# A change to a kernel

A Trainium2 kernel in Tile for eight cores. Each change is traced through the code before it is run; then its result is given, and at the end why.

## The inputs

From the reference program:

~~~python
kernel_name = 'mk_conv_preact_d2_conv_nhwc512_r2_5e03ec'
_drawn_inputs = setup_float32
def setup_float32(seed: int=0):
    np.random.seed(seed)
    _w = jnp.asarray
    def _rec_inputs():
        import jax
        import jax.numpy as jnp
        _gk = jax.random.key(0)
        x = -0.0003929 + 0.9999 * jax.random.normal(jax.random.fold_in(_gk, 1), (8, 32, 32, 256), jnp.float32)
        return x
    x = _rec_inputs()
    def _L0_conv_setup():
        import jax, jax.numpy as jnp
        import numpy as np
        DIM = 256
        NUM_HEADS = 8
        B, NW, W = (8, 32, 32)
        key = jax.random.key(0)
        k1, k2, k3 = jax.random.split(key, 3)
        x = jax.random.normal(k1, (B, NW, W, DIM), dtype=jnp.float32)
        w_qkv = jax.random.normal(k2, (DIM, 3 * DIM), dtype=jnp.float32) * DIM ** (-0.5)
        w_proj = jax.random.normal(k3, (DIM, DIM), dtype=jnp.float32) * DIM ** (-0.5)
        b_proj = jnp.zeros((DIM,), dtype=jnp.float32)
        return {'x': x, 'w_qkv': w_qkv, 'w_proj': w_proj, 'b_proj': b_proj}
    _L0_conv_all = _L0_conv_setup()
    _L0_conv_in = {k: v for k, v in _L0_conv_all.items() if k in ('w_qkv', 'w_proj', 'b_proj')}
    del _L0_conv_all
    def _L1_conv_setup():
        import jax, jax.numpy as jnp
        import numpy as np
        key = jax.random.key(0)
        k1, k2, k3, k4, k5 = jax.random.split(key, 5)
        B, H, W, C = (4, 32, 32, 256)
        ratio = 8
        d = C // ratio
        x = jax.random.normal(k1, (B, H, W, C), dtype=jnp.float32)
        Wq = jax.random.normal(k2, (C, d), dtype=jnp.float32) * np.sqrt(2.0 / C)
        Wk = jax.random.normal(k3, (C, d), dtype=jnp.float32) * np.sqrt(2.0 / C)
        Wv = jax.random.normal(k4, (C, C), dtype=jnp.float32) * np.sqrt(2.0 / C)
        gamma = jax.random.normal(k5, (1,), dtype=jnp.float32)
        return {'x': x, 'Wq': Wq, 'Wk': Wk, 'Wv': Wv, 'gamma': gamma}
    _L1_conv_all = _L1_conv_setup()
    _L1_conv_in = {k: v for k, v in _L1_conv_all.items() if k in ('Wq', 'Wk', 'Wv', 'gamma')}
    del _L1_conv_all
    return {'x': x, 'L0_conv_w_qkv': _L0_conv_in['w_qkv'], 'L0_conv_w_proj': _L0_conv_in['w_proj'], 'L0_conv_b_proj': _L0_conv_in['b_proj'], 'L1_conv_Wq': _L1_conv_in['Wq'], 'L1_conv_Wk': _L1_conv_in['Wk'], 'L1_conv_Wv': _L1_conv_in['Wv'], 'L1_conv_gamma': _L1_conv_in['gamma']}
def setup_float32(seed=0):
    import zlib
    import numpy as np
    out = dict(_drawn_inputs(seed))
    spreads = {'L0_conv_b_proj': (0.0, 0.1)}
    factors = {}
    for name, (base, spread) in spreads.items():
        noise = np.random.default_rng([zlib.crc32(name.encode()), seed]).standard_normal(out[name].shape)
        drawn = base * np.exp(spread * noise) if base else spread * noise
        out[name] = jnp.asarray(drawn.astype(out[name].dtype))
    for name, factor in factors.items():
        out[name] = (out[name] * factor).astype(out[name].dtype)
    return out
def setup_inputs():
    return {k: jnp.asarray(v).astype(jnp.bfloat16) for k, v in setup_float32(0).items()}
~~~

## The kernel

This version passes the check below.

~~~python
import ml_dtypes
import numpy as np
from concourse import mybir
import concourse.bass as bass
from concourse.libnrt import PhysicalAddress, get_dma_mask_from_physical, logical_to_physical_core_id
BF = mybir.dt.bfloat16
F32 = mybir.dt.float32
U32 = mybir.dt.uint32
ALU = mybir.AluOpType
ACTF = mybir.ActivationFunctionType
AX = mybir.AxisListType
ENG = mybir.EngineType
ALLCORES = ("core_a", "core_b", "hbm")
def input_shard_spec():
    return {"x": (ALLCORES, None, None, None)}
def _consts():
    eye = np.eye(128, dtype=np.float32)
    blk32 = np.kron(np.eye(4), np.ones((32, 32))).astype(np.float32)
    eyex = np.repeat(np.tile(np.eye(32, dtype=np.float32), (4, 1)), 16, axis=1)
    cb = np.concatenate([eye, blk32, eyex], axis=1).astype(ml_dtypes.bfloat16)
    grp = np.kron(np.eye(16), np.ones((8, 8))).astype(np.float32) / (8 * 1024.0)
    e2 = np.zeros((128, 1), np.float32)
    e2[32] = e2[96] = 1.0
    mask = np.kron(np.eye(4), np.ones((32, 1))).astype(np.float32)
    cf = np.concatenate([grp, e2, mask], axis=1).astype(np.float32)
    return cb, cf
def kernel(tc, ins, outs):
    nc = tc.nc
    x, out = ins["x"], outs[0]
    T, C, H = 8, 256, 4
    SCALE = 32 ** -0.5
    xv = x.rearrange("b h w c -> (b h w) c").rearrange("(t p) c -> p t c", p=128)
    ov = out.rearrange("b h w c -> b (h w) c").rearrange("b (t p) c -> p b t c", p=128)
    cb, cf = _consts()
    cb_d = nc.inline_tensor(cb, name="const_bf")
    cf_d = nc.inline_tensor(cf, name="const_f32")
    with tc.sbuf_pool(name="sb", bufs=1) as sb, tc.sbuf_pool(name="wk", bufs=3) as wk, \
            tc.manual_schedule(engines={ENG.PE}):
        x_sb = sb.tile([128, T, C], BF, name="x_sb")
        wqkv = sb.tile([128, 2, 768], BF, name="wqkv")
        wpr = sb.tile([128, 8, 256], BF, name="wpr")
        wq1 = sb.tile([128, 2, 2, 64], BF, name="wq1")
        wk1 = sb.tile([128, 2, 2, 64], BF, name="wk1")
        wv1 = sb.tile([128, 2, 256], BF, name="wv1")
        cbt = sb.tile([128, 768], BF, name="cbt")
        cft = sb.tile([128, 133], F32, name="cft")
        b_bc = sb.tile([128, 256], BF, name="b_bc")
        gam = sb.tile([128, 1], BF, name="gam")
        gamf = sb.tile([128, 1], F32, name="gamf")
        ident, bones, eyex = cbt[:, 0:128], cbt[:, 128:256], cbt[:, 256:768]
        grpm, e2c, hmask = cft[:, 0:128], cft[:, 128:129], cft[:, 129:133]
        warm = sb.tile([128, 512], BF, name="warm")
        ones1 = sb.tile([128, 1], BF, name="ones1")
        vbd = [sb.tile([128, 16, 128, 2], BF, name=f"vbd{i}") for i in range(2)]
        kbd = [sb.tile([128, 32, 4, 32], BF, name=f"kbd{i}") for i in range(2)]
        v1 = sb.tile([128, T, 257], BF, name="v1")
        x1 = sb.tile([128, T, 2, 129], BF, name="x1")
        xb = sb.tile([128, T, C], F32, name="xb")
        nc.sync.dma_start(out=x_sb[:, 0:4], in_=xv[:, 0:4])
        nc.scalar.dma_start(out=x_sb[:, 4:8], in_=xv[:, 4:8])
        nc.sync.dma_start(out=cbt[:, 0:128], in_=cb_d[:, 0:128])
        nc.scalar.dma_start(out=cft[:], in_=cf_d[:, :])
        nc.sync.dma_start(out=wqkv[:], in_=ins["L0_conv_w_qkv"].rearrange("(k p) d -> p k d", p=128))
        nc.scalar.preload_act_table_set("natural_log_exp_and_others")
        nc.vector.memset(warm[:].bitcast(U32), 0)
        nc.vector.memset(ones1[:], 1.0)
        nc.gpsimd.memset(wq1[:].bitcast(U32), 0)
        nc.gpsimd.memset(wk1[:].bitcast(U32), 0)
        for i in range(2):
            nc.gpsimd.memset(vbd[i][:].bitcast(U32), 0)
        nc.gpsimd.memset(v1[:, :, 256:257], 1.0)
        nc.gpsimd.memset(x1[:, :, :, 128:129], 1.0)
        nc.sync.dma_start(out=cbt[:, 128:768], in_=cb_d[:, 128:768])
        nc.sync.dma_start(out=b_bc[:], in_=ins["L0_conv_b_proj"][:].unsqueeze(0).broadcast_to([128, 256]))
        for h in range(H):
            nc.sync.dma_start(out=wpr[32 * h:32 * h + 32], in_=ins["L0_conv_w_proj"].rearrange("(q d) c -> d q c", d=32))
        nc.sync.dma_start(out=wv1[:], in_=ins["L1_conv_Wv"].rearrange("(k p) d -> p k d", p=128))
        for r in range(2):
            nc.sync.dma_start(out=wq1[:, :, r, 0:32], in_=ins["L1_conv_Wq"].rearrange("(k p) d -> p k d", p=128))
            nc.sync.dma_start(out=wk1[:, :, r, 0:32], in_=ins["L1_conv_Wk"].rearrange("(k p) d -> p k d", p=128))
        nc.sync.dma_start(out=gam[:], in_=ins["L1_conv_gamma"][:].unsqueeze(0).broadcast_to([128, 1]))
        for t in (0, 1, 4, 5):
            nc.gpsimd.tensor_tensor(out=xb[:, t], in0=x_sb[:, t], in1=b_bc[:], op=ALU.add)
        nc.gpsimd.tensor_copy(gamf[:], gam[:])
        def heat(wps, n):
            for i in range(n):
                nc.tensor.matmul(wps[:], lhsT=warm[:, 0:128], rhs=warm[:], start=True, stop=True)
        def gn_stats(g, pool, tag, fill):
            st = sb.tile([128, 4], F32, name=f"st{tag}")
            nc.vector.tensor_scalar(out=st[:, 0:2], in0=g[:, :, 128], scalar1=-1.0, scalar2=None, op0=ALU.mult)
            for ck in range(2):
                junk = wk.tile([128, 128], BF, name="junk")
                nc.vector.scalar_tensor_tensor(out=junk[:], in0=g[:, ck, 0:128], scalar=1.0, in1=ident, op0=ALU.mult,
                                               op1=ALU.mult, accum_out=st[:, 2 + ck:3 + ck])
            fill(0)
            pg = pool.tile([128, 4], F32, name="pg", tag="ps")
            nc.tensor.matmul(pg[:], lhsT=grpm, rhs=st[:], start=True, stop=True)
            fill(1)
            nm = sb.tile([128, 2], F32, name=f"nm{tag}")
            nc.vector.tensor_copy(nm[:], pg[:, 0:2])
            m2 = sb.tile([128, 2], F32, name=f"m2{tag}")
            nc.vector.tensor_tensor(out=m2[:], in0=nm[:], in1=nm[:], op=ALU.mult)
            var = sb.tile([128, 2], F32, name=f"var{tag}")
            nc.vector.scalar_tensor_tensor(out=var[:], in0=pg[:, 2:4], scalar=1e-5, in1=m2[:], op0=ALU.add, op1=ALU.subtract)
            lnv = sb.tile([128, 2], F32, name=f"lnv{tag}")
            nc.scalar.activation(out=lnv[:], in_=var[:], func=ACTF.Ln)
            rstd = sb.tile([128, 2], F32, name=f"rstd{tag}")
            nc.scalar.activation(out=rstd[:], in_=lnv[:], func=ACTF.Exp, scale=-0.5)
            nb = sb.tile([128, 1], F32, name=f"nb{tag}")
            nc.scalar.activation(out=nb[:], in_=nm[:, 1:2], func=ACTF.Copy, scale=rstd[:, 1:2])
            return rstd, nm, nb
        def norm_evac(hT, psT, stats):
            rstd, nm, nb = stats
            for ck, hf, e in ((0, 0, "v"), (1, 0, "a"), (0, 1, "v"), (1, 1, "v")):
                sl = slice(hf * 512, hf * 512 + 512)
                if e == "v":
                    nc.vector.tensor_scalar(out=hT[:, ck, sl], in0=psT[ck][hf][:], scalar1=nm[:, ck:ck + 1],
                                            scalar2=rstd[:, ck:ck + 1], op0=ALU.add, op1=ALU.mult)
                else:
                    nc.scalar.activation(out=hT[:, ck, sl], in_=psT[ck][hf][:], func=ACTF.Identity, scale=rstd[:, ck:ck + 1], bias=nb[:])
        hT = sb.tile([128, 2, 1024], BF, name="hT")
        kT = sb.tile([128, 2, 1024], BF, name="kT")
        vT = [sb.tile([128, 16, 32, 2], BF, name=f"vT{i}") for i in range(2)]
        vX = [sb.tile([128, 16, 32, 2], BF, name=f"vX{i}") for i in range(2)]
        qT = sb.tile([128, 2, 1024], BF, name="qT")
        oT = [sb.tile([128, 8, 2, 16, 4], BF, name=f"oT{i}") for i in range(2)]
        h1T = sb.tile([128, 2, 1024], BF, name="h1T")
        q_aug = sb.tile([128, 1024], BF, name="q_aug")
        kS = sb.tile([128, 1024], BF, name="kS")
        with tc.psum_pool(name="psA", bufs=8, reuse_waits="tile") as ps:
            wps = ps.tile([128, 512], F32, name="wps", tag="ps")
            heat(wps, 6)
            g0 = ps.tile([128, 2, 129], F32, name="g0", tag="ps")
            xps = [[ps.tile([128, 512], BF, name=f"xT{ck}{hf}", tag="ps") for hf in range(2)] for ck in range(2)]
            for t in range(T):
                for ck in range(2):
                    blk = x_sb[:, t, ck * 128:ck * 128 + 128]
                    nc.tensor.matmul(g0[:, ck, 0:128], lhsT=blk, rhs=blk, start=(t == 0 and ck == 0), stop=(t == T - 1), skip_group_check=True)
                    nc.tensor.matmul(g0[:, ck, 128:129], lhsT=blk, rhs=ones1[:], start=False, stop=(t == T - 1), skip_group_check=True)
            def fill0(k):
                for t in range(T):
                    nc.tensor.transpose(xps[k][t // 4][:, t % 4 * 128:t % 4 * 128 + 128], x_sb[:, t, k * 128:k * 128 + 128], ident)
                if k:
                    heat(wps, 5)
            norm_evac(hT, xps, gn_stats(g0, ps, "a", fill0))
            def proj(base, hg, hf):
                p = ps.tile([128, 512], F32, name="pq", tag="ps")
                for ck in range(2):
                    nc.tensor.matmul(p[:], lhsT=wqkv[:, ck, base + hg * 128:base + hg * 128 + 128],
                                     rhs=hT[:, ck, hf * 512:hf * 512 + 512], start=(ck == 0), stop=(ck == 1))
                return p
            def evac(o, i, e):
                if e == "a":
                    nc.scalar.copy(out=o, in_=i)
                else:
                    nc.vector.tensor_copy(o, i)
            def v_unit(hg, hf, e):
                p = proj(512, hg, hf)
                evac(vT[hg][:, hf * 8:hf * 8 + 8].rearrange("p w k v -> p w v k"),
                     p[:].rearrange("p (w v k) -> p w v k", v=2, k=32), e)
            def v_block(hg):
                nc.vector.transpose(out=vX[hg][:].rearrange("p w k v -> p (w k v)").bitcast(F32),
                                    in_=vT[hg][:].rearrange("p w k v -> p (w k v)").bitcast(F32))
                for h in range(H):
                    nc.sync.dma_start(out=vbd[hg][32 * h:32 * h + 32, :, 32 * h:32 * h + 32, :], in_=vX[hg][32 * h:32 * h + 32])
            def k_unit(hg, hf, e):
                evac(kT[:, hg, hf * 512:hf * 512 + 512], proj(256, hg, hf)[:], e)
            def q_unit(hg, hf, e):
                evac(qT[:, hg, hf * 512:hf * 512 + 512], proj(0, hg, hf)[:], e)
            def k_mask(hg, w0, nw):
                kk = kT[:, hg, w0 * 32:(w0 + nw) * 32].rearrange("p (w k) -> p w k", k=32)
                for h in range(H):
                    nc.vector.tensor_scalar(out=kbd[hg][:, w0:w0 + nw, h], in0=kk, scalar1=hmask[:, h:h + 1], scalar2=None, op0=ALU.mult)
            B = [dict() for _ in range(4)]
            def S(b):
                hg, w0 = b // 2, (b % 2) * 16
                s = B[b]["s"] = ps.tile([128, 32, 16], F32, name="s", tag="ps")
                for g in range(16):
                    w = w0 + g
                    nc.tensor.matmul(s[:, :, g], lhsT=kbd[hg][:, w].rearrange("p h k -> p (h k)"), rhs=qT[:, hg, w * 32:w * 32 + 32],
                                     start=(g == 0), stop=False, skip_group_check=True)
            def MX(b):
                m = wk.tile([128, 16], BF, name="m")
                nc.vector.tensor_reduce(out=m[:], in_=B[b]["s"][:].rearrange("p q g -> p g q"), axis=AX.X, op=ALU.max, apply_transpose=True, negate=True)
                D = B[b]["D"] = wk.tile([128, 32, 16], BF, name="D")
                nc.vector.tensor_tensor(out=D[:], in0=eyex.rearrange("p (q g) -> p q g", g=16),
                                        in1=m[:].unsqueeze(1).broadcast_to([128, 32, 16]), op=ALU.mult)
            def DM(b):
                nc.tensor.matmul(B[b]["s"][:].rearrange("p a b -> p (a b)"), lhsT=bones, rhs=B[b]["D"][:].rearrange("p a b -> p (a b)"),
                                 start=False, stop=True, skip_group_check=True)
            def EX(b):
                PT = B[b]["PT"] = wk.tile([128, 512], BF, name="PT")
                nc.scalar.activation(out=PT[:], in_=B[b]["s"][:].rearrange("p a b -> p (a b)"), func=ACTF.Exp, scale=SCALE)
            def RS(b):
                r = B[b]["r"] = ps.tile([128, 512], F32, name="r", tag="ps")
                nc.tensor.matmul(r[:], lhsT=bones, rhs=B[b]["PT"][:], start=True, stop=True)
            def LN(b):
                lnr = wk.tile([128, 512], F32, name="lnr")
                nc.scalar.activation(out=lnr[:], in_=B[b]["r"][:], func=ACTF.Ln)
                rinv = B[b]["ri"] = wk.tile([128, 512], F32, name="rinv")
                nc.scalar.activation(out=rinv[:], in_=lnr[:], func=ACTF.Exp, scale=-1.0)
            def PV(b):
                hg, w0 = b // 2, (b % 2) * 16
                o = B[b]["o"] = ps.tile([128, 512], F32, name="o", tag="ps")
                o3 = o[:].rearrange("p (q g) -> p q g", g=16)
                p3 = B[b]["PT"][:].rearrange("p (q g) -> p q g", g=16)
                for g in range(16):
                    w = w0 + g
                    nc.tensor.matmul(o3[:, :, g], lhsT=vbd[hg][:, w // 2, :, w % 2], rhs=p3[:, :, g], start=True, stop=True)
            def OE(b):
                hg, hf = b // 2, b % 2
                nc.vector.tensor_tensor(out=oT[hg][:, :, hf].rearrange("p ql g qh -> p qh ql g"),
                                        in0=B[b]["o"][:].rearrange("p (qh ql g) -> p qh ql g", ql=8, g=16),
                                        in1=B[b]["ri"][:].rearrange("p (qh ql g) -> p qh ql g", ql=8, g=16), op=ALU.mult)
            PP = {}
            def PR(hg):
                pp = PP[hg] = [ps.tile([128, 256], F32, name="pp", tag="ps") for i in range(H)]
                for h in range(2, H):
                    nc.tensor.matmul(pp[h][:], lhsT=ident, rhs=x_sb[:, 4 * hg + h, :], start=True, stop=False, skip_group_check=True)
                    nc.tensor.matmul(pp[h][:], lhsT=ident, rhs=b_bc[:], start=False, stop=False, skip_group_check=True)
            def PJ(hg):
                for q in range(8):
                    for h in range(H):
                        pr = slice(32 * h, 32 * h + 32)
                        nc.tensor.matmul(PP[hg][h][:], lhsT=oT[hg][pr, q].rearrange("p f g qh -> p (f g qh)"), rhs=wpr[pr, q, :],
                                         start=(q == 0 and h < 2), stop=(q == 7), skip_group_check=True)
            def XE(hg):
                for h in (0, 2, 1, 3):
                    t = 4 * hg + h
                    dst = x1[:, t, :, 0:128]
                    src = PP[hg][h][:].rearrange("p (k c) -> p k c", k=2)
                    if h >= 2:
                        nc.scalar.copy(out=dst, in_=src)
                    else:
                        nc.vector.tensor_tensor(out=dst, in0=src, in1=xb[:, t].rearrange("p (k c) -> p k c", k=2), op=ALU.add)
            G1 = {}
            def GN2(hg):
                if hg == 0:
                    G1["g"] = ps.tile([128, 2, 129], F32, name="g1", tag="ps")
                for t in (4 * hg, 4 * hg + 2, 4 * hg + 1, 4 * hg + 3):
                    for ck in range(2):
                        nc.tensor.matmul(G1["g"][:, ck, :], lhsT=x1[:, t, ck, 0:128], rhs=x1[:, t, ck, :], start=(t == 0 and ck == 0),
                                         stop=(t == T - 1), skip_group_check=True)
            v_unit(0, 0, "a")
            v_unit(0, 1, "v")
            k_unit(0, 0, "a")
            v_block(0)
            k_unit(0, 1, "a")
            k_mask(0, 0, 16)
            q_unit(0, 0, "a")
            q_unit(0, 1, "a")
            k_mask(0, 16, 16)
            v_unit(1, 0, "a")
            S(0)
            v_unit(1, 1, "a")
            MX(0)
            k_unit(1, 0, "a")
            S(1)
            v_block(1)
            q_unit(1, 0, "a")
            DM(0)
            MX(1)
            EX(0)
            k_unit(1, 1, "a")
            k_mask(1, 0, 16)
            DM(1)
            q_unit(1, 1, "a")
            EX(1)
            RS(0)
            S(2)
            LN(0)
            PV(0)
            MX(2)
            RS(1)
            k_mask(1, 16, 16)
            LN(1)
            S(3)
            DM(2)
            EX(2)
            PV(1)
            OE(0)
            MX(3)
            RS(2)
            DM(3)
            EX(3)
            LN(2)
            OE(1)
            PV(2)
            RS(3)
            LN(3)
            OE(2)
            PV(3)
            PR(0)
            PJ(0)
            OE(3)
            XE(0)
            PR(1)
            PJ(1)
            GN2(0)
            XE(1)
            GN2(1)
            x1ps = [[ps.tile([128, 512], BF, name=f"x1T{ck}{hf}", tag="ps") for hf in range(2)] for ck in range(2)]
            wp1 = ps.tile([128, 512], F32, name="wp1", tag="ps")
            def fill1(k):
                for t in range(T):
                    nc.tensor.transpose(x1ps[k][t // 4][:, t % 4 * 128:t % 4 * 128 + 128], x1[:, t, k, 0:128], ident)
                if k:
                    heat(wp1, 6)
            norm_evac(h1T, x1ps, gn_stats(G1["g"], ps, "b", fill1))
        SCH = [(128 * i, 128) for i in range(8)]
        NS = len(SCH)
        mine = [sb.tile([128, n // 128, C], BF, name=f"mine{c}") for c, (i0, n) in enumerate(SCH)]
        every = [sb.tile([128, 8, n // 128, C], BF, name=f"every{c}") for c, (i0, n) in enumerate(SCH)]
        with tc.psum_pool(name="psS", bufs=2, reuse_waits="tile") as psS, tc.psum_pool(name="psB", bufs=2, reuse_waits="tile") as psB:
            negm = sb.tile([128, 8], BF, name="negm")
            PT1 = [wk.tile([128, 8, 128], BF, name="PT1") for c in range(8)]
            def KQ(w1, dst, hf, q, e, tag="st"):
                sl = slice(hf * 512, hf * 512 + 512)
                p = psB.tile([128, 512], F32, name="pk", tag=tag)
                for ck in range(2):
                    nc.tensor.matmul(p[:], lhsT=w1[:, ck].rearrange("p r c -> p (r c)"), rhs=h1T[:, ck, sl], start=(ck == 0), stop=(ck == 1))
                if q and e == "a":
                    nc.scalar.activation(out=dst[:, sl], in_=p[:], func=ACTF.Identity, bias=e2c)
                elif q:
                    nc.vector.tensor_scalar(out=dst[:, sl], in0=p[:], scalar1=e2c, scalar2=None, op0=ALU.add)
                else:
                    evac(dst[:, sl], p[:], e)
            def V1(t2, e):
                p = psB.tile([128, 2, 256], F32, name="pv", tag="b")
                for i in range(2):
                    t = 2 * t2 + i
                    for ck in range(2):
                        nc.tensor.matmul(p[:, i, :], lhsT=h1T[:, ck, t * 128:t * 128 + 128], rhs=wv1[:, ck, :],
                                         start=(ck == 0), stop=(ck == 1))
                if e == "a":
                    nc.scalar.activation(out=v1[:, 2 * t2:2 * t2 + 2, 0:256], in_=p[:], func=ACTF.Copy, scale=gamf[:])
                else:
                    nc.vector.tensor_scalar(out=v1[:, 2 * t2:2 * t2 + 2, 0:256], in0=p[:], scalar1=gamf[:], scalar2=None, op0=ALU.mult)
            SS = {}
            def S1(it):
                s = SS[it] = psS.tile([128, 1024], F32, name="s1")
                for hf in range(2):
                    pr = slice(64 * hf, 64 * hf + 64)
                    nc.tensor.matmul(s[:, hf * 512:hf * 512 + 512], lhsT=kS[pr, it * 128:it * 128 + 128],
                                     rhs=q_aug[pr, hf * 512:hf * 512 + 512], start=True, stop=True)
            def M1(it):
                nc.vector.tensor_reduce(out=negm[:, it:it + 1], in_=SS[it][:], axis=AX.X, op=ALU.max, negate=True)
            def MR(it):
                sl = slice(it * 128, it * 128 + 128)
                mr = SS[it][:, 0:128]
                nc.tensor.matmul(mr, lhsT=negm[:, it:it + 1].broadcast_to([128, 128]), rhs=ident, start=True, stop=True)
                for r in range(2):
                    nc.scalar.copy(out=kS[64 * r + 32:64 * r + 33, sl], in_=mr[64 * r + 32:64 * r + 33, :])
            def ST(it):
                st = [psB.tile([128, 4, 128], F32, name="st", tag="st") for r in range(2)]
                for i in range(4):
                    for r in range(2):
                        jt = 4 * r + i
                        pr = slice(64 * r, 64 * r + 64)
                        nc.tensor.matmul(st[r][:, i, :], lhsT=q_aug[pr, jt * 128:jt * 128 + 128], rhs=kS[pr, it * 128:it * 128 + 128],
                                         start=True, stop=True)
                for r in range(2):
                    nc.scalar.activation(out=PT1[it][:, 4 * r:4 * r + 4, :], in_=st[r][:], func=ACTF.Exp)
            PO = {}
            def PV1(it):
                po = PO[it] = psB.tile([128, 257], F32, name="po", tag="b")
                for jt in range(T):
                    nc.tensor.matmul(po[:], lhsT=PT1[it][:, jt, :], rhs=v1[:, jt, :], start=(jt == 0), stop=(jt == T - 1))
            def Y(it):
                po = PO[it]
                ri = wk.tile([128, 1], F32, name="ri")
                nc.vector.reciprocal(ri[:], po[:, 256:257])
                nc.vector.scalar_tensor_tensor(out=mine[it][:, 0].rearrange("p (k c) -> p k c", k=2),
                                               in0=po[:, 0:256].rearrange("p (k c) -> p k c", k=2), scalar=ri[:],
                                               in1=x1[:, it, :, 0:128], op0=ALU.mult, op1=ALU.add)
            KQ(wk1, kS, 0, False, "v")
            KQ(wq1, q_aug, 0, True, "a")
            KQ(wq1, q_aug, 1, True, "v", "b")
            V1(0, "a")
            S1(0)
            M1(0)
            S1(1)
            M1(1)
            V1(1, "a")
            MR(0)
            V1(2, "v")
            ST(0)
            V1(3, "v")
            S1(2)
            M1(2)
            MR(1)
            ST(1)
            KQ(wk1, kS, 1, False, "a", "b")
            S1(3)
            M1(3)
            for it in range(8):
                if it < 6:
                    MR(it + 2)
                PV1(it)
                if it < 6:
                    ST(it + 2)
                if it < 4:
                    S1(it + 4)
                    M1(it + 4)
                Y(it)
        with tc.collective(replica_groups=[list(range(8))], shared_outs=[e[:] for e in every], sems=NS) as cc:
            for arm in tc.SwitchCoreId([ENG.Pool, ENG.SP], n=512):
                rank = arm.logical % 8
                if rank == 0:
                    cc.wait_entry_barrier(synchronizes=[])
                    for c, (i0, n) in enumerate(SCH):
                        t0, nt = i0 // 128, n // 128
                        nc.sync.dma_start(out=ov[:, 0, t0:t0 + nt], in_=mine[c][:])
                        cc.wait_inc(cc.sems[c], 3 * 16 + 4 * 8, acquire=[every[c][:]])
                        for i in range(nt):
                            nc.sync.dma_start(out=ov[:, 1:8, t0 + i], in_=every[c][:, 1:8, i])
                    continue
                dst = logical_to_physical_core_id(arm.logical - rank, arm.node_id_4, trn_type="TRN2")
                pa = PhysicalAddress.from_phys(dst, node_id=arm.node_id_4)
                mask = get_dma_mask_from_physical(arm.pa.phys, dst)
                for c in range(NS):
                    cc.remote_dma(every[c][:, rank], mine[c][:], remote_sem=cc.sems[c], pid=pa.pnc,
                                  routing_id=pa.rid, dma_engine_mask=mask)
~~~

## The check

Each version is built for the chip and then run in the instruction-level simulator with its race detector on. The run must end, and the outputs must be finite and agree with the reference within bounds. A version can fail by a data race, a semaphore race, a deadlock, NaN or inf, wrong values, a read of memory that it has not written, or a refusal by the build. The simulator fills memory that was never written with NaN and refuses most reads of bytes that still belong to an earlier tile. Tile gives a tile its slot at its first write; tiles of one tag take their slots in the order in which the code first writes them, while other ready work may be reordered; a deadlock over slots is found when the kernel is built.

## Change 1, to the kernel above

~~~diff
--- before.py
+++ after.py
@@ -21,8 +21,7 @@
     grp = np.kron(np.eye(16), np.ones((8, 8))).astype(np.float32) / (8 * 1024.0)
     e2 = np.zeros((128, 1), np.float32)
     e2[32] = e2[96] = 1.0
-    mask = np.kron(np.eye(4), np.ones((32, 1))).astype(np.float32)
-    cf = np.concatenate([grp, e2, mask], axis=1).astype(np.float32)
+    cf = np.concatenate([grp, e2], axis=1).astype(np.float32)
     return cb, cf
 def kernel(tc, ins, outs):
     nc = tc.nc
@@ -43,16 +42,15 @@
         wk1 = sb.tile([128, 2, 2, 64], BF, name="wk1")
         wv1 = sb.tile([128, 2, 256], BF, name="wv1")
         cbt = sb.tile([128, 768], BF, name="cbt")
-        cft = sb.tile([128, 133], F32, name="cft")
+        cft = sb.tile([128, 129], F32, name="cft")
         b_bc = sb.tile([128, 256], BF, name="b_bc")
         gam = sb.tile([128, 1], BF, name="gam")
         gamf = sb.tile([128, 1], F32, name="gamf")
         ident, bones, eyex = cbt[:, 0:128], cbt[:, 128:256], cbt[:, 256:768]
-        grpm, e2c, hmask = cft[:, 0:128], cft[:, 128:129], cft[:, 129:133]
+        grpm, e2c = cft[:, 0:128], cft[:, 128:129]
         warm = sb.tile([128, 512], BF, name="warm")
         ones1 = sb.tile([128, 1], BF, name="ones1")
-        vbd = [sb.tile([128, 16, 128, 2], BF, name=f"vbd{i}") for i in range(2)]
-        kbd = [sb.tile([128, 32, 4, 32], BF, name=f"kbd{i}") for i in range(2)]
+        vN = sb.tile([128, 8, 256], BF, name="vN")
         v1 = sb.tile([128, T, 257], BF, name="v1")
         x1 = sb.tile([128, T, 2, 129], BF, name="x1")
         xb = sb.tile([128, T, C], F32, name="xb")
@@ -66,8 +64,6 @@
         nc.vector.memset(ones1[:], 1.0)
         nc.gpsimd.memset(wq1[:].bitcast(U32), 0)
         nc.gpsimd.memset(wk1[:].bitcast(U32), 0)
-        for i in range(2):
-            nc.gpsimd.memset(vbd[i][:].bitcast(U32), 0)
         nc.gpsimd.memset(v1[:, :, 256:257], 1.0)
         nc.gpsimd.memset(x1[:, :, :, 128:129], 1.0)
         nc.sync.dma_start(out=cbt[:, 128:768], in_=cb_d[:, 128:768])
@@ -120,10 +116,8 @@
                     nc.scalar.activation(out=hT[:, ck, sl], in_=psT[ck][hf][:], func=ACTF.Identity, scale=rstd[:, ck:ck + 1], bias=nb[:])
         hT = sb.tile([128, 2, 1024], BF, name="hT")
         kT = sb.tile([128, 2, 1024], BF, name="kT")
-        vT = [sb.tile([128, 16, 32, 2], BF, name=f"vT{i}") for i in range(2)]
-        vX = [sb.tile([128, 16, 32, 2], BF, name=f"vX{i}") for i in range(2)]
         qT = sb.tile([128, 2, 1024], BF, name="qT")
-        oT = [sb.tile([128, 8, 2, 16, 4], BF, name=f"oT{i}") for i in range(2)]
+        oT = [sb.tile([128, 8, 8, 4, 4], BF, name=f"oT{i}") for i in range(2)]
         h1T = sb.tile([128, 2, 1024], BF, name="h1T")
         q_aug = sb.tile([128, 1024], BF, name="q_aug")
         kS = sb.tile([128, 1024], BF, name="kS")
@@ -154,64 +148,72 @@
                     nc.scalar.copy(out=o, in_=i)
                 else:
                     nc.vector.tensor_copy(o, i)
-            def v_unit(hg, hf, e):
-                p = proj(512, hg, hf)
-                evac(vT[hg][:, hf * 8:hf * 8 + 8].rearrange("p w k v -> p w v k"),
-                     p[:].rearrange("p (w v k) -> p w v k", v=2, k=32), e)
-            def v_block(hg):
-                nc.vector.transpose(out=vX[hg][:].rearrange("p w k v -> p (w k v)").bitcast(F32),
-                                    in_=vT[hg][:].rearrange("p w k v -> p (w k v)").bitcast(F32))
-                for h in range(H):
-                    nc.sync.dma_start(out=vbd[hg][32 * h:32 * h + 32, :, 32 * h:32 * h + 32, :], in_=vX[hg][32 * h:32 * h + 32])
+            def v_unit(i, e):
+                p = ps.tile([128, 2, 256], F32, name="pv0", tag="ps")
+                for k in range(2):
+                    for ck in range(2):
+                        nc.tensor.matmul(p[:, k], lhsT=hT[:, ck, (2 * i + k) * 128:(2 * i + k) * 128 + 128], rhs=wqkv[:, ck, 512:768],
+                                         start=(ck == 0), stop=(ck == 1))
+                evac(vN[:, 2 * i:2 * i + 2], p[:], e)
             def k_unit(hg, hf, e):
                 evac(kT[:, hg, hf * 512:hf * 512 + 512], proj(256, hg, hf)[:], e)
             def q_unit(hg, hf, e):
                 evac(qT[:, hg, hf * 512:hf * 512 + 512], proj(0, hg, hf)[:], e)
-            def k_mask(hg, w0, nw):
-                kk = kT[:, hg, w0 * 32:(w0 + nw) * 32].rearrange("p (w k) -> p w k", k=32)
-                for h in range(H):
-                    nc.vector.tensor_scalar(out=kbd[hg][:, w0:w0 + nw, h], in0=kk, scalar1=hmask[:, h:h + 1], scalar2=None, op0=ALU.mult)
             B = [dict() for _ in range(4)]
-            def S(b):
-                hg, w0 = b // 2, (b % 2) * 16
-                s = B[b]["s"] = ps.tile([128, 32, 16], F32, name="s", tag="ps")
-                for g in range(16):
-                    w = w0 + g
-                    nc.tensor.matmul(s[:, :, g], lhsT=kbd[hg][:, w].rearrange("p h k -> p (h k)"), rhs=qT[:, hg, w * 32:w * 32 + 32],
-                                     start=(g == 0), stop=False, skip_group_check=True)
+            def S(hg):
+                s = [ps.tile([128, 32, 2, 8], F32, name="s", tag="ps") for i in range(2)]
+                for i in range(2):
+                    B[2 * hg + i]["s"] = s[i]
+                for h in (0, 2, 1, 3):
+                    pr = slice(32 * h, 32 * h + 32)
+                    for w4 in range(8):
+                        for j in range(4):
+                            sl = slice((w4 * 4 + j) * 32, (w4 * 4 + j) * 32 + 32)
+                            nc.tensor.matmul(s[h // 2][32 * j:32 * j + 32, :, h % 2, w4], lhsT=kT[pr, hg, sl], rhs=qT[pr, hg, sl],
+                                             start=(h % 2 == 0 and w4 == 0), stop=False, skip_group_check=True)
             def MX(b):
                 m = wk.tile([128, 16], BF, name="m")
-                nc.vector.tensor_reduce(out=m[:], in_=B[b]["s"][:].rearrange("p q g -> p g q"), axis=AX.X, op=ALU.max, apply_transpose=True, negate=True)
+                nc.vector.tensor_reduce(out=m[:], in_=B[b]["s"][:].rearrange("p q h g -> p (h g) q"), axis=AX.X, op=ALU.max, apply_transpose=True, negate=True)
                 D = B[b]["D"] = wk.tile([128, 32, 16], BF, name="D")
                 nc.vector.tensor_tensor(out=D[:], in0=eyex.rearrange("p (q g) -> p q g", g=16),
                                         in1=m[:].unsqueeze(1).broadcast_to([128, 32, 16]), op=ALU.mult)
             def DM(b):
-                nc.tensor.matmul(B[b]["s"][:].rearrange("p a b -> p (a b)"), lhsT=bones, rhs=B[b]["D"][:].rearrange("p a b -> p (a b)"),
+                nc.tensor.matmul(B[b]["s"][:].rearrange("p a h b -> p (a h b)"), lhsT=bones, rhs=B[b]["D"][:].rearrange("p a b -> p (a b)"),
                                  start=False, stop=True, skip_group_check=True)
             def EX(b):
                 PT = B[b]["PT"] = wk.tile([128, 512], BF, name="PT")
-                nc.scalar.activation(out=PT[:], in_=B[b]["s"][:].rearrange("p a b -> p (a b)"), func=ACTF.Exp, scale=SCALE)
-            def RS(b):
-                r = B[b]["r"] = ps.tile([128, 512], F32, name="r", tag="ps")
-                nc.tensor.matmul(r[:], lhsT=bones, rhs=B[b]["PT"][:], start=True, stop=True)
+                nc.scalar.activation(out=PT[:], in_=B[b]["s"][:].rearrange("p a h b -> p (a h b)"), func=ACTF.Exp, scale=SCALE)
+            def RP(hg):
+                r = [ps.tile([128, 8, 8, 2, 4], F32, name="r", tag="ps") for i in range(2)]
+                o = [ps.tile([128, 8, 8, 2, 4], F32, name="o", tag="ps") for i in range(2)]
+                for i in range(2):
+                    B[2 * hg + i].update(r=r[i], o=o[i])
+                pt = [B[2 * hg + i]["PT"][:].rearrange("p (qh ql h w) -> p ql h w qh", ql=8, h=2, w=8) for i in range(2)]
+                for jj in range(2):
+                    for j2 in range(2):
+                        j = 2 * j2 + jj
+                        pr = slice(32 * j, 32 * j + 32)
+                        for h in range(H):
+                            nc.tensor.matmul(r[j2][32 * h:32 * h + 32, :, :, jj], lhsT=bones[pr, pr], rhs=pt[h // 2][pr, :, h % 2],
+                                             start=True, stop=True)
+                    for j2 in range(2):
+                        j = 2 * j2 + jj
+                        pr = slice(32 * j, 32 * j + 32)
+                        for w4 in range(8):
+                            for h in range(H):
+                                nc.tensor.matmul(o[j2][32 * h:32 * h + 32, :, w4, jj],
+                                                 lhsT=vN[pr, w4, hg * 128 + h * 32:hg * 128 + h * 32 + 32],
+                                                 rhs=pt[h // 2][pr, :, h % 2, w4], start=True, stop=True)
             def LN(b):
                 lnr = wk.tile([128, 512], F32, name="lnr")
-                nc.scalar.activation(out=lnr[:], in_=B[b]["r"][:], func=ACTF.Ln)
+                nc.scalar.activation(out=lnr[:], in_=B[b]["r"][:].rearrange("p a w j b -> p (a w j b)"), func=ACTF.Ln)
                 rinv = B[b]["ri"] = wk.tile([128, 512], F32, name="rinv")
                 nc.scalar.activation(out=rinv[:], in_=lnr[:], func=ACTF.Exp, scale=-1.0)
-            def PV(b):
-                hg, w0 = b // 2, (b % 2) * 16
-                o = B[b]["o"] = ps.tile([128, 512], F32, name="o", tag="ps")
-                o3 = o[:].rearrange("p (q g) -> p q g", g=16)
-                p3 = B[b]["PT"][:].rearrange("p (q g) -> p q g", g=16)
-                for g in range(16):
-                    w = w0 + g
-                    nc.tensor.matmul(o3[:, :, g], lhsT=vbd[hg][:, w // 2, :, w % 2], rhs=p3[:, :, g], start=True, stop=True)
             def OE(b):
-                hg, hf = b // 2, b % 2
-                nc.vector.tensor_tensor(out=oT[hg][:, :, hf].rearrange("p ql g qh -> p qh ql g"),
-                                        in0=B[b]["o"][:].rearrange("p (qh ql g) -> p qh ql g", ql=8, g=16),
-                                        in1=B[b]["ri"][:].rearrange("p (qh ql g) -> p qh ql g", ql=8, g=16), op=ALU.mult)
+                hg, j2 = b // 2, b % 2
+                nc.vector.tensor_tensor(out=oT[hg][:, :, :, 2 * j2:2 * j2 + 2].rearrange("p a w j b -> p (a w) (j b)"),
+                                        in0=B[b]["o"][:].rearrange("p a w j b -> p (a w) (j b)"),
+                                        in1=B[b]["ri"][:].rearrange("p (x y) -> p x y", y=8), op=ALU.mult)
             PP = {}
             def PR(hg):
                 pp = PP[hg] = [ps.tile([128, 256], F32, name="pp", tag="ps") for i in range(H)]
@@ -222,7 +224,7 @@
                 for q in range(8):
                     for h in range(H):
                         pr = slice(32 * h, 32 * h + 32)
-                        nc.tensor.matmul(PP[hg][h][:], lhsT=oT[hg][pr, q].rearrange("p f g qh -> p (f g qh)"), rhs=wpr[pr, q, :],
+                        nc.tensor.matmul(PP[hg][h][:], lhsT=oT[hg][pr, q].rearrange("p w j qh -> p (w j qh)"), rhs=wpr[pr, q, :],
                                          start=(q == 0 and h < 2), stop=(q == 7), skip_group_check=True)
             def XE(hg):
                 for h in (0, 2, 1, 3):
@@ -241,57 +243,43 @@
                     for ck in range(2):
                         nc.tensor.matmul(G1["g"][:, ck, :], lhsT=x1[:, t, ck, 0:128], rhs=x1[:, t, ck, :], start=(t == 0 and ck == 0),
                                          stop=(t == T - 1), skip_group_check=True)
-            v_unit(0, 0, "a")
-            v_unit(0, 1, "v")
             k_unit(0, 0, "a")
-            v_block(0)
+            q_unit(0, 0, "v")
             k_unit(0, 1, "a")
-            k_mask(0, 0, 16)
-            q_unit(0, 0, "a")
-            q_unit(0, 1, "a")
-            k_mask(0, 16, 16)
-            v_unit(1, 0, "a")
+            q_unit(0, 1, "v")
+            k_unit(1, 0, "a")
+            q_unit(1, 0, "v")
+            k_unit(1, 1, "a")
             S(0)
-            v_unit(1, 1, "a")
             MX(0)
-            k_unit(1, 0, "a")
+            q_unit(1, 1, "v")
+            MX(1)
+            v_unit(0, "a")
+            v_unit(1, "a")
+            DM(0)
+            EX(0)
+            v_unit(2, "a")
+            DM(1)
+            EX(1)
+            v_unit(3, "a")
             S(1)
-            v_block(1)
-            q_unit(1, 0, "a")
-            DM(0)
-            MX(1)
-            EX(0)
-            k_unit(1, 1, "a")
-            k_mask(1, 0, 16)
-            DM(1)
-            q_unit(1, 1, "a")
-            EX(1)
-            RS(0)
-            S(2)
+            MX(2)
+            RP(0)
             LN(0)
-            PV(0)
-            MX(2)
-            RS(1)
-            k_mask(1, 16, 16)
+            MX(3)
             LN(1)
-            S(3)
+            OE(0)
             DM(2)
             EX(2)
-            PV(1)
-            OE(0)
-            MX(3)
-            RS(2)
             DM(3)
             EX(3)
+            OE(1)
+            RP(1)
             LN(2)
-            OE(1)
-            PV(2)
-            RS(3)
+            PR(0)
+            PJ(0)
             LN(3)
             OE(2)
-            PV(3)
-            PR(0)
-            PJ(0)
             OE(3)
             XE(0)
             PR(1)
~~~

### Trace

1. The hunks, in order.
 - `_consts`: `mask` is dropped, so `cf` is [128, 129].
 - `cft` is [128, 129] and `hmask` goes. `vbd` and `kbd` go, and `vN` [128, 8, 256] arrives.
 - The `vbd` memsets go.
 - `vT` and `vX` go. `oT` becomes [128, 8, 8, 4, 4].
 - `v_unit` now produces token-major V. `v_block` and `k_mask` go.
 - `S` takes a head group and fills two banks by 32x32 matmuls. `MX`, `DM` and `EX` get a new column order.
 - `RP` replaces `RS` and `PV`. `LN` and `OE` are relaid.
 - `PJ` renames its `lhsT` axes.
 - The call order is rewritten. All new PSUM tiles use tag "ps" with 8 slots.

2. Constants. grp is 128 columns wide and e2 is 1, which makes 129. `e2c` is `cft[:, 128:129]`, unchanged, and no printed line still uses `hmask`. The later `mask` in the collective is its own local. SBUF use falls.

3. `v_unit`. Is `vN` complete and correctly indexed? For i=0 and k=0, `lhsT` is hT columns 0:128 and `rhs` is wqkv 512:768, giving [128 tokens, 256]. For i=3 and k=1 the columns are 896:1024. The tile [128, 2, 256] F32 is 2048 bytes, one bank. Each k group stops before the next one starts, and a second start clears bits but not data, as the Trainium skill's PSUM page says. Token t*128+p lands in `vN[p, t]`. Window w = 4*w4+j therefore sits at partitions 32j..32j+31 of slice w4. All four calls precede `RP(0)` on PE, whose order is manual.

4. `S(0)`, numbers. h=0, w4=0, j=0 reads kT and qT partitions 0:32, columns 0:32, and writes `s[0][0:32, :, 0, 0]`, 32 columns of step 16. A middle trip, h=2, w4=3, j=2, uses columns 448:480, rows 64:96, and output partitions 64:96 of `s[1]`. The last, h=3, w4=7, j=3, uses columns 992:1024 and output partitions 96:128. Tile positions at 0/32/64/96 are legal. All halves of kT and qT group 0 are evacuated by the four earlier units. For group 1, `q_unit(1, 1)` precedes `S(1)`.

5. Do the start flags destroy anything? start is true for h=0 and h=2 at w4=0, once for each j. Each clears its bank over quadrant j only. The four starts thus hit four different quadrants. Later columns of the quadrant, h=1 included, find clear bits and overwrite. The bits are then set on all 512 columns, so `DM` with `start=False` adds everywhere. No second start reaches the bank before `DM`.

6. Can different row tiles meet in one bank? The order `(0, 2, 1, 3)` puts rows 0:32 into `s[0]`, then 32 matmuls of rows 64:96 into `s[1]`, and only then rows 32:64 into `s[0]`. Tile gives two TensorE writes queue order only, so this is a real exposure. The TensorE page states that matmuls start and end in program order and that tiles overlap with starts of about 4 ns. Between the last h=0 and the first h=1 matmul lie 32 matmuls, eight in succession on each of four tiles; those on one tile must stream one after another. Eight times 32 columns is 256 cycles of streaming, past one matmul's 32 columns plus its array drain. The same spacing stands between h=2 and h=3. No overlap follows, though the margin is spacing and not a semaphore.

7. `RP`, same question. jj=0 writes `r[0]` from rows 0:32 (four column tiles), `r[1]` from rows 64:96, then `o[0]` and `o[1]` with 32 each. jj=1 writes `r[0]` from rows 32:64, some 68 matmuls after the earlier `r[0]` writes. `o[0]` from rows 32:64 comes after the 32 of `o[1]` and eight r matmuls of 256 columns. Within one burst the row tile is fixed and only column tiles vary, which the PSUM page allows for one bank.

8. `MX`, `DM`, `EX`. `s` has columns q*16 + h*8 + w. "p q h g -> p (h g) q" merges steps 8 and 1 into 16 columns of step 1, the same strides as before. Block j now holds keys of one window; m[32j+q, hw] is the negated max. `eyex` spreads it, and `bones` sums inside the 32-block, so each key row receives its query's value. `PT` flattens to the same q, h, w order.

9. `RP` shapes. `pt` views q as qh*8+ql. `pt[..][pr, :, h%2]` is [32, 8, 8, 4], steps 16, 1, 128. The output `r[j2][.., :, :, jj]` is [32, 8, 8, 4], 256 columns. Three free dimensions fit the 4-D operand layout on the SBUF page. `bones[pr, pr]` is all ones, so each head-dimension row gets the key sum. For o, w4=7, h=3, j=3 reads `vN[96:128, 7, hg*128+96 : +128]` against [32, 8, 4] and writes partitions 96:128. Every (w4, jj, h) is written, so each o and r bank is full before `LN` and `OE`.

10. `LN`, `OE`, `PJ`. r flattens as (ql, w, jj, qh). `ri` split by y=8 gives 64 by 8, matching o. In `oT` the slice of two j has steps 128, 16, 4, 1, and 128 = 8*16, so both merges are legal. j = 2*j2+jj agrees with `RP`. `PJ` columns are w4*16+j*4+qh = 4*window+qh, as the old f, g, qh. `OE` has one PSUM input per operand pair, o; `ri` is SBUF.

11. Slots. Before `S(0)`: wps, g0, xps and pg drain into k and q tiles, each freed by its copy. Around `v_unit`: two s, q, up to four pv, seven. At `RP(0)`: two s of group 1, two r, two o, six. At `PR(0)`/`PJ(0)`: two r, two o, four pp, eight, while `LN(2)`, `LN(3)`, `OE(2)`, `OE(3)` depend on no PE work later than `RP(1)`. `PJ(0)` needs `OE(0)` and `OE(1)`, which precede. `PR(1)` waits on releases by those and `XE(0)`. No cycle appears. In wk with three slots, the fourth PT waits on `RP(0)`, the fourth D on `DM(0)`, the fourth rinv on `OE(0)`, all earlier.

12. Forecast. Index, flag and slot checks all close. The riskiest access is row tiles 0 and 1 sharing bank `s[0]`; `for h in (0, 2, 1, 3):` separates them by 32 ordered matmuls, and `RP`'s jj loop does likewise. A pass is expected, with a PSUM conflict as the main remaining risk.

Verdict before the run: it passes the check (chance of passing: 77 in 100).

### Result

The version failed with a data race.

~~~text
concourse.bass_interp.WorkerRaceCondition: Worker process crashed during simulation: 1 (exit code 1), 2 (exit code 1), 3 (exit code 1), 4 (exit code 1), 5 (exit code 1), 6 (exit code 1), 7 (exit code 1), 8 (exit code 1)
Worker 1 raised bass_rust.PsumBankConflict: PSUM bank conflict (core 0): PE WRITE(s_276) and the earlier PE WRITE(s_276) both use PSUM bank 3, partitions 0-31, and nothing orders them: the earlier instruction is PE instruction #205 and engine PE is only synchronized with PE instructions through #135. PSUM collision: two Tensor Engine matmuls from different row tiles (stationary operands at SBUF partitions 0 and 32, tiling mode 32x32) write the same PSUM bank quadrant (partitions 0-31 and 0-31) without ordering. The PE array runs different row tiles of one tiling mode concurrently; on trn2 this [cut]
Prior Instruction I-306 :  PE Matmult out=[dt.float32@s_276_set+7:[[512, 32], [16, 32]]] in=[dt.bfloat16@qT_150_set+896:[[2048, 32], [1, 32]], dt.bfloat16@kT_149_set+896:[[2048, 32], [1, 32]]] start_tensor_calc=False stop_tensor_calc=False tile_size=(32, 32) tile_position=(0, 0) ldweights=False  layer=timed_kernel
Current Instruction I-342 :  PE Matmult out=[dt.float32@s_276_set+8:[[512, 32], [16, 32]]] in=[dt.bfloat16@qT_150_set+65536:[[2048, 32], [1, 32]], dt.bfloat16@kT_149_set+65536:[[2048, 32], [1, 32]]] start_tensor_calc=False stop_tensor_calc=False tile_size=(32, 32) tile_position=(32, 0) ldweights=False  layer=timed_kernel
Prior Instruction Traceback:
File "kernel.py", line 253, in kernel
S(0)
File "kernel.py", line 172, in S
nc.tensor.matmul(s[h // 2][32 * j:32 * j + 32, :, h % 2, w4], lhsT=kT[pr, hg, sl], rhs=qT[pr, hg, sl],
~~~

## Trying a fix

The earlier matmul, #205, is the write with h=0, w4=7, j=0: output column offset 7, tile position (0, 0). The current one is h=1, w4=0, j=0: offset 8, tile position (32, 0). Both write `s[0]` on partitions 0-31 of bank 3, and PE has waited only through #135. Step 6 saw this exposure but took 32 intervening matmuls for an order. The `S` that the change introduced puts two row tiles in one bank. `RP` repeats the slip: jj=0 and jj=1 fill each `r[j2]` and `o[j2]` from different row tiles. The message is cut after "on trn2 this". One repair is to make PE wait for the first row tile's completion. A VectorE read of all its matmuls does so, because Tile serializes two engines on one bank. Separate tiles would double the banks.

~~~diff
--- before.py
+++ after.py
@@ -166,4 +166,8 @@
                     B[2 * hg + i]["s"] = s[i]
                 for h in (0, 2, 1, 3):
+                    if h == 1:
+                        for i in range(2):
+                            seen = wk.tile([128, 8], F32, name="seen")
+                            nc.vector.tensor_copy(seen[:], s[i][:, 0, 0, :])
                     pr = slice(32 * h, 32 * h + 32)
                     for w4 in range(8):
@@ -191,4 +195,8 @@
                 pt = [B[2 * hg + i]["PT"][:].rearrange("p (qh ql h w) -> p ql h w qh", ql=8, h=2, w=8) for i in range(2)]
                 for jj in range(2):
+                    if jj == 1:
+                        for t in r + o:
+                            seen = wk.tile([128, 8], F32, name="seen")
+                            nc.vector.tensor_copy(seen[:], t[:, 0, :, 0, 0])
                     for j2 in range(2):
                         j = 2 * j2 + jj
~~~

Each copy reads eight columns on 128 partitions, one column per w4, so it depends on every matmul of the first row tile. The next write to that bank should wait for the copy. `seen` adds 96 bytes per partition in three slots and no PSUM; `S(hg)` gains two reads, `RP(hg)` four. The risk is that Tile tracks disjoint columns without an edge, or that a layout or slot fault in `RP` shows next. A pass is likely. Chance of passing: 77 in 100.

The patched version passed the check.

The pass confirms that the copies into `seen` order the row tiles in `S` and `RP`; it was not run on a chip. The patch cures the fault: PE waits for a read that depended on every matmul of the first row tile. It gives up the overlap of the two row tiles' matmuls and adds VectorE work to PE's path. No run tested the `RP` hunk alone, so its need rests on the code. No further place needs mending.

## Why change 1 failed

The deciding rule is in the message and on the Trainium skill's PSUM page: different row tiles may not access one PSUM bank at the same time, and software must synchronize them. Before the change, `kbd` and `vbd` held zero-padded blocks on all 128 partitions, so every matmul of `S` and `PV` used the full rows, as `RS` did with `bones`, and no second row tile wrote their banks. Measured collisions of this kind give error 1004 or wrong sums. Whether the intervening matmuls always keep these two apart on a chip was not tested.

The trace in hindsight. Step 6 closed the exposure with "256 cycles of streaming", that is, by timing. The check asks for an ordering, and `for h in (0, 2, 1, 3):` contains none. In-order starts and ends were also taken as separation, although the TensorE page shows different row tiles running concurrently.

Step 7 closed `RP` the same way. Its counts hold: after the `r[0]` writes of jj=0 come 4 for `r[1]` and 64 for `o`, which is 68 to the next `r[0]` write, and between the last `o[0]` write of jj=0 and the first of jj=1 lie 32 plus 8. The closure does not hold, because a count of matmuls is not an ordering. The patched version orders both places through VectorE reads.

Step 12 named the right access and still forecast a pass. The PSUM page's sentence on row tiles, applied to `pr` and `h // 2`, settled it beforehand.

To carry over. When a change splits matmuls into row tiles, list for each PSUM bank quadrant the row tiles that write it, and require between different ones of one tiling mode a wait for the earlier matmuls' completion, for instance through another engine's read of their results, or an explicit drain; matmuls of the same tiling mode to another bank in between order nothing by themselves.
